# A change to a kernel

A Trainium2 kernel in Tile. Each change is traced through the code before it is run; then its result is given, and at the end why.

## The inputs

From the reference program:

~~~python
kernel_name = 'mk_macaron_d2_jaxref_r4_c1d1af'
~~~

The reference program's inputs, by name, type and shape:

~~~text
L0_attn_x: float32 [8, 1024, 256]
L0_attn_Wqkv_w: float32 [768, 256]
L0_attn_Wqkv_b: float32 [768]
L0_attn_out_w: float32 [256, 256]
L0_attn_out_b: float32 [256]
L0_attn_gamma_raw: float32 [16]
L0_ffn_w_gate: float32 [704, 256]
L0_ffn_w_up: float32 [704, 256]
L0_ffn_w_down: float32 [256, 704]
L1_attn_w_q: float32 [256, 256]
L1_attn_w_k: float32 [256, 256]
L1_attn_w_v: float32 [256, 256]
L1_attn_w_o: float32 [256, 256]
L1_attn_gate: float32 [16]
L1_attn_memories: float32 [4, 16, 16, 16]
L1_attn_memory_norms: float32 [4, 16, 16]
L1_ffn_W1: float32 [1024, 256]
L1_ffn_b1: float32 [1024]
L1_ffn_W2: float32 [256, 1024]
L1_ffn_b2: float32 [256]
~~~

## The kernel

This version passes the check below. Parts that the changes do not touch are left out, as marked.

~~~python
from contextlib import ExitStack
from types import SimpleNamespace
import concourse.bass as bass
import concourse.tile as tile
from concourse import mybir
from concourse.masks import make_identity
from concourse._compat import with_exitstack
F32 = mybir.dt.float32
F32R = mybir.dt.float32r
I32 = mybir.dt.int32
AF = mybir.ActivationFunctionType
ALU = mybir.AluOpType
AX = mybir.AxisListType
PSUM = bass.MemoryType.PSUM
P = 128
D = 256
H = 16
HD = 16
HT = 8
G = 4
TG = G * P
# ... lines 22 to 24 left out
FP4_MAGIC = 2.0**22 - 64.0
FP4_LEAST = 1.25 * FP4_MAGIC
# ... lines 27 to 54 left out
):
    nc = tc.nc
    NB, S, _ = x.shape
    NG = NB * S // TG
    GB = S // TG
    CB = S // P
    NI = w_gate.shape[0]
# ... lines 62 to 66 left out
    NHALF = NI // 2
    NW = 2 * NI // P
    x_v = x.rearrange("b s d -> (b s) d").rearrange("(g t p) d -> g p t d", t=G, p=P)
    out_v = out.rearrange("b s d -> (b s) d").rearrange("(g t p) d -> g p t d", t=G, p=P)
    const = ctx.enter_context(tc.tile_pool(name="const", bufs=1))
    xpool = ctx.enter_context(tc.tile_pool(name="xpool", bufs=1))
    xn_pool = ctx.enter_context(tc.tile_pool(name="xn_pool", bufs=1))
    ln_pool = ctx.enter_context(tc.tile_pool(name="ln_pool", bufs=2))
# ... lines 75 to 85 left out
    quarters = [(w_gate, 0), (w_up, 0), (w_gate, NHALF), (w_up, NHALF)]
    def load_rows(eng, n0, n1):
        at, end = n0 * P, n1 * P
        while at < end:
            (w, row), off = quarters[at // NHALF], at % NHALF
            n = min(NHALF - off, end - at)
# ... lines 92 to 105 left out
    X = []
    for g in range(NG):
        xg = xpool.tile([P, G, D], F32, name=f"x_{g}")
        X.append(xg)
# ... lines 110 to 116 left out
    wd_n = raw.tile([P, 2, NI], F32, name="wd_n")
    for g in range(1, NG):
        nc.sync.dma_start(out=X[g], in_=x_v[g])
# ... lines 120 to 147 left out
    ones = const.tile([P, P], F32, name="ones")
    nc.gpsimd.memset(ones, 1.0)
    tri = const.tile([P, P], F32, name="tri")
    nc.gpsimd.affine_select(
        out=tri, in_=ones, pattern=[[1, P]], compare_op=ALU.is_ge, fill=0.0, base=0,
# ... lines 153 to 155 left out
    nc.gpsimd.affine_select(
        out=blk8, in_=ones[:, 0:HT], pattern=[[-HD, HT]], compare_op=ALU.is_ge, fill=0.0, base=0,
# ... lines 158 to 164 left out
    nc.vector.tensor_reduce(
        pm, blk8.rearrange("p (h e) -> p e h", e=2), AX.X, ALU.add
# ... lines 167 to 169 left out
        def pin(ins):
            e = ins.ins.engine
            if e in last:
                tc.add_manual_dep(
                    ins.ins, last[e].name,
                    mybir.DependencyInfo(
                        mybir.DependencyClass.NoSync, mybir.DependencyReason.DATA
                    ),
                    reason="order",
                )
            if not loose:
                last[e] = ins.ins
            return ins
# ... lines 183 to 189 left out
    pin, behind = order_keeper()
    def tile_stats(xt, mv):
        st = ln_pool.tile([P, 6], F32, tag="ln_s1", name="ln_s1")
        pin(nc.vector.bn_stats(out=st, in_=xt))
        pin(nc.vector.bn_aggr(out=mv, in_=st))
    def norm_terms(mv, r, b):
        n = mv.shape[1]
        va = ln_pool.tile([P, n], F32, tag="ln_va", name="ln_va", bufs=1)
        def seed():
            pin(nc.vector.tensor_scalar(va, mv[:, :, 1], LN_EPS, None, ALU.add))
# ... lines 200 to 204 left out
            pin(nc.vector.tensor_scalar(b, mv[:, :, 0], -1.0, None, ALU.mult))
# ... lines 206 to 211 left out
    def statistics(sizes, dues):
        mv = ln_pool.tile([P, NG * G, 2], F32, tag="ln_mv", name="ln_mv")
        lr = ln_pool.tile([P, NG * G], F32, tag="ln_r", name="ln_r")
        lb = ln_pool.tile([P, NG * G], F32, tag="ln_b", name="ln_b")
        def work(g0, size):
            out = []
            for n in range(G * g0, G * (g0 + size)):
                out.append(lambda n=n: tile_stats(X[n // G][:, n % G, :], mv[:, n, :]))
            n = slice(G * g0, G * (g0 + size))
            terms = []
            def term(k):
                if not terms:
                    terms.extend(norm_terms(mv[:, n, :], lr[:, n], lb[:, n]))
# ... lines 225 to 228 left out
        for size in sizes:
            size = min(size, NG - g0)
# ... lines 231 to 238 left out
            begun, g0 = due, g0 + size
        def advance(u):
            for share in plan.get(u, ()):
                share()
        def normalize(dst, g, only=None, pin=lambda ins: ins, apart=False):
            def centred(j):
                n = G * g + j
                pin(
                    nc.scalar.activation(
                        dst[:, j, :], X[g][:, j, :], AF.Identity, bias=lb[:, n : n + 1]
                    )
                )
            def scaled(j):
                n = G * g + j
                pin(
                    nc.scalar.activation(
                        dst[:, j, :], dst[:, j, :], AF.Copy, scale=lr[:, n : n + 1]
                    )
                )
            tiles = range(G) if only is None else (only,)
            if apart:
                for j in tiles:
                    centred(j)
            for j in tiles:
                if not apart:
                    centred(j)
                scaled(j)
        return SimpleNamespace(
            mv=mv, lr=lr, first=first, advance=advance, normalize=normalize
        )
# ... lines 269 to 275 stand in the diff
            (GB + 3, 3, 4, NG), [max(0, G * (g - GB) - 3) for g in range(NG)]
        ),
    }
    begun = {}
    def begin(kind, left):
        if kind not in begun:
            ln = statistics(*PLANS[kind])
            begun[kind] = [ln, list(ln.first)]
        ln, shares = begun[kind]
        for _ in range(-(-len(shares) // left)):
            shares.pop(0)()
        if left == 1:
            xn = xn_pool.tile([P, G, D], F32, tag="xn", name="xn")
            ln.normalize(xn, 0)
            begun[kind] = (ln, xn)
    def fp4_scale(v, pool, mul, pin):
        vb = v.rearrange("p (b k) -> p b k", k=16)
        np_, nb, _ = vb.shape
        am = pool.tile([P, nb], F32, tag="q_am", name="q_am")[:np_]
        pin(nc.vector.tensor_reduce(am, vb, AX.X, ALU.max, apply_absolute_value=True))
        sc = pool.tile([P, nb], F32, tag="q_sc", name="q_sc")[:np_]
        pin(nc.vector.tensor_scalar(sc, am, -1.0 / 6.0, -1e-12, ALU.mult, ALU.min))
        rs = pool.tile([P, nb], F32, tag="q_rs", name="q_rs")[:np_]
        pin(nc.vector.tensor_scalar(rs, sc, -FP4_TIE, None, ALU.mult))
        pin(nc.vector.reciprocal(rs, rs))
        pin(mul.tensor_tensor(vb, vb, rs[:, :, None].to_broadcast([np_, nb, 16]), ALU.mult))
        return sc
    def fp4_round(v, sc, pool, mul, pin):
        vb = v.rearrange("p (b k) -> p b k", k=16)
        np_, nb, _ = vb.shape
        mg = pool.tile([P, nb * 16], F32, tag="q_mg", name="q_mg")[:np_]
        nc.scalar.activation(mg, v, AF.Abs, scale=FP4_MAGIC)
        pin(nc.vector.scalar_tensor_tensor(v, mg, FP4_LEAST, v, ALU.max, ALU.add))
        pin(nc.vector.scalar_tensor_tensor(v, mg, FP4_LEAST, v, ALU.max, ALU.subtract))
        pin(mul.tensor_tensor(vb, vb, sc[:, :, None].to_broadcast([np_, nb, 16]), ALU.mult))
    def transpose_group(src, dst, psum, tag, both_act=False, pin=lambda ins: ins):
        for k in range(2):
            pt = psum.tile([P, TG], F32, tag=tag, name="pt")
            for j in range(G):
                pin(
                    nc.tensor.transpose(
                        pt[:, j * P : (j + 1) * P], src[:, j, k * P : (k + 1) * P], ident
                    )
                )
            if k == 0 or both_act:
                nc.scalar.copy(dst[:, k, :], pt)
            else:
                pin(nc.vector.tensor_copy(dst[:, k, :], pt))
    def fp4_first(xn, mg, pool):
        v = xn.rearrange("p t d -> p (t d)")
        vb = v.rearrange("p (b k) -> p b k", k=16)
        nb = G * D // 16
        wide = [P, nb, 16]
        am = pool.tile([P, nb], F32, tag="q0_am", name="q_am")
        pin(nc.vector.tensor_reduce(am, vb, AX.X, ALU.max, apply_absolute_value=True))
        sc = pool.tile([P, nb], F32, tag="q0_sc", name="q_sc")
        pin(nc.vector.tensor_scalar(sc, am, -1.0 / 6.0, -1e-12, ALU.mult, ALU.min))
        rs = pool.tile([P, nb], F32, tag="q0_rs", name="q_rs")
# ... lines 334 to 345 stand in the diff
    with (
        tc.tile_pool(name="prep_ps", bufs=2, space=PSUM, side="right") as prep_ps,
        tc.tile_pool(name="prep_pq", bufs=1, space=PSUM, side="right") as prep_pq,
        tc.tile_pool(name="prep_q", bufs=2, side="right") as prep_q,
    ):
        qp0 = prep_pq.tile([P, 2, 512], F32, name="qp0")
        mg0 = prep_pq.tile([P, 1024], F32, name="mg0")
        mg1 = prep_pq.tile([P, 1024], F32, name="mg1")
        A0.dec = w_a0.tile([P, 4, 4, P], F32, name="dec")
        A0.gq = w_a0.tile([P, 2, P], F32, name="gq")
        A0.gk = w_a0.tile([P, H], F32, name="gk")
        A0.gs = w_a0.tile([P, 2], F32, name="gs")
        ea = prep_q.tile([P, H + 2], F32, name="ea", bufs=1)
        def log_decays():
            pin(nc.scalar.activation(gsig, gsig, AF.Sigmoid))
            pin(nc.scalar.activation(ea, A0.lng, AF.Abs))
            pin(nc.scalar.activation(ea, ea, AF.Exp, scale=-1.0))
            pin(nc.scalar.activation(ea, ea, AF.Ln, bias=1.0))
        ii = prep_q.tile([P, P], I32, name="ii", bufs=1)
        df = prep_q.tile([P, P], F32, name="df", bufs=1)
        nc.gpsimd.iota(ii, pattern=[[1, P]], base=0, channel_multiplier=-1)
        nc.gpsimd.tensor_copy(df, ii)
        nc.gpsimd.tensor_scalar(df, df, 0.0, 1.0, ALU.max, ALU.mult)
        ii2 = prep_q.tile([P, P], I32, name="ii2", bufs=1)
        tf = prep_q.tile([P, P], F32, name="tf", bufs=1)
        nc.gpsimd.iota(ii2, pattern=[[1, P]], base=1, channel_multiplier=0)
        nc.gpsimd.tensor_copy(tf, ii2)
        ii3 = prep_q.tile([P, 1], I32, name="ii3", bufs=1)
        sf = prep_q.tile([P, 1], F32, name="sf", bufs=1)
        nc.gpsimd.iota(ii3, pattern=[[0, 1]], base=P - 1, channel_multiplier=-1)
        nc.gpsimd.tensor_copy(sf, ii3)
        def factors():
            pin(nc.vector.scalar_tensor_tensor(A0.lng, A0.lng, 0.0, ea, ALU.min, ALU.subtract))
            pin(nc.scalar.activation(A0.gk, A0.lng[:, 0:H], AF.Exp, scale=sf))
            pin(nc.scalar.activation(A0.gs, A0.lng[:, H : H + 2], AF.Exp, scale=float(P)))
            for m in range(2):
                pin(
                    nc.scalar.activation(
                        A0.gq[:, m, :], tf, AF.Exp, scale=A0.lng[:, H + m : H + m + 1]
                    )
                )
        def decays(heads):
            for h in heads:
                pin(
                    nc.scalar.activation(
                        A0.dec[:, h % HT // 2, h // HT * 2 + h % 2, :], df, AF.Exp,
                        scale=A0.lng[:, h : h + 1],
                    )
                )
        def scale_part(v, bank, at, cuts):
# ... lines 396 to 399 left out
            pin(nc.vector.tensor_reduce(am, vb, AX.X, ALU.max, apply_absolute_value=True))
# ... lines 401 to 404 left out
            sc = prep_q.tile([P, nb], F32, tag="q_sc", name="q_sc", bufs=3)
            pin(nc.scalar.copy(sc, sp))
            out = []
            for b0, b1 in zip(cuts, cuts[1:]):
# ... lines 409 to 414 left out
                def magnitude(mg, part=part):
                    nm = 16 * (part.stop - part.start)
                    pin(
                        nc.scalar.activation(
                            mg[:, :nm], v[:, 16 * part.start : 16 * part.stop], AF.Abs,
                            scale=FP4_MAGIC,
                        )
                    )
                def round_part(mg, part=part, wide=wide):
                    vp = v[:, 16 * part.start : 16 * part.stop]
                    mg = mg[:, : 16 * wide[1]]
                    for op in (ALU.add, ALU.subtract):
                        pin(nc.vector.scalar_tensor_tensor(vp, mg, FP4_LEAST, vp, ALU.max, op))
                    pin(
                        nc.gpsimd.tensor_tensor(
                            vb[:, part], vb[:, part], sc[:, part, None].to_broadcast(wide),
# ... lines 431 to 433 left out
                out.append((magnitude, round_part))
# ... lines 435 to 437 left out
        def weights_turn(n0, n1):
            pts = []
            for k in range(2):
# ... lines 441 to 448 left out
                pts.append(pt)
# ... lines 450 to 453 left out
        ln = statistics(*PLANS["start"])
# ... lines 455 to 459 left out
        for share in ln.first:
            share()
        xn = xn_pool.tile([P, G, D], F32, tag="xn", name="xn")
        ln.normalize(xn, 0, pin=pin, apart=True)
        round_a(mg0)
        copied_a = weights_turn(0, 3)
        round_b(mg1)
        factors()
        decays(range(0, 3))
        ((mag_x, round_x),) = scale_part(
            xn.rearrange("p t d -> p (t d)"), 0, 128, (0, G * D // 16)
        )
        decays(range(3, 8))
        mag_x(mg0)
        copied_a()
        copied_b = weights_turn(3, 6)
        (mag_c, round_c), (mag_d, round_d) = scale_part(rows(6, NW), 1, 128, (0, 48, 80))
        decays(range(8, 12))
        mag_c(mg1)
        copied_b()
        round_x(mg0)
        mag_d(mg0)
        decays(range(12, H))
        for k in range(2):
            pt = prep_ps.tile([P, TG], F32, tag="pt", name="pt")
            for j in range(G):
                pin(
                    nc.tensor.transpose(
                        pt[:, j * P : (j + 1) * P], xn[:, j, k * P : (k + 1) * P], ident
                    )
                )
            pin(nc.scalar.copy(xt_0[:, k, :], pt))
        round_c(mg1)
        copied_c = weights_turn(6, 9)
# ... lines 494 to 499 stand in the diff
        wd_sc[c] = fp4_scale(wd_n[:, c, :], raw, nc.gpsimd, pin)
    def prep_down(c):
        fp4_round(wd_n[:, c, :], wd_sc.pop(c), raw, nc.gpsimd, pin)
    def prep_down_turn(ps, tag):
        for i, (k0, kn) in enumerate(DCH):
            pt = ps.tile([P, D], F32, tag=tag, name="ptd")
            for c in range(2):
                pin(
                    nc.tensor.transpose(
                        pt[:kn, c * P : (c + 1) * P], wd_n[:, c, k0 : k0 + kn], ident
                    )
                )
            pin(nc.scalar.copy(wd[:kn, i, :], pt[:kn, :]))
    def load_a0():
        A0.wqkv = w_a0.tile([P, 2, 3 * D], F32, name="wqkv")
        A0.ow = w_a0.tile([P, 2, D], F32, name="ow")
        A0.bq = w_a0.tile([P, 2], F32, name="bq")
        A0.bk = w_a0.tile([P, 2], F32, name="bk")
        A0.bv = w_a0.tile([P, D], F32, name="bv")
        A0.ob = w_a0.tile([P, D], F32, name="ob")
        nc.sync.dma_start(out=A0.bv, in_=wqkv_b[2 * D : 3 * D].partition_broadcast(P))
        nc.sync.dma_start(out=A0.ob, in_=out_b.partition_broadcast(P))
        A0.bqp = w_a0.tile([P, 2, 2], F32, name="bqp")
        nc.sync.dma_start(out=A0.wqkv, in_=wqkv_t.rearrange("(k p) n -> p k n", p=P))
        nc.sync.dma_start(out=A0.ow, in_=out_w_t.rearrange("(k p) n -> p k n", p=P))
        nc.sync.dma_start(out=A0.bq, in_=wqkv_b[0:D].rearrange("(m p) -> p m", p=P))
        nc.sync.dma_start(out=A0.bk, in_=wqkv_b[D : 2 * D].rearrange("(m p) -> p m", p=P))
    def prep_decay(r):
        for me in range(4):
# ... lines 529 to 535 left out
    def prep_ternary(w, raw_w, prep, ps, tag):
# ... lines 537 to 540 left out
        def sums():
            pin(
                nc.vector.tensor_reduce(
                    ab, raw_w.rearrange("p k n -> p (k n)"), AX.X, ALU.add,
# ... lines 545 to 547 left out
        def total():
            pa = ps.tile([P, 1], F32, tag=tag, name="pa")
            pin(nc.tensor.matmul(pa, lhsT=ones, rhs=ab, start=True, stop=True))
            pin(nc.vector.tensor_scalar(rc, pa, 1.0 / (P * n), 1e-8, ALU.mult, ALU.max))
            pin(nc.vector.reciprocal(rc, rc))
        def rounded(q):
# ... lines 554 to 558 left out
            pin(
                nc.vector.scalar_tensor_tensor(
                    w[:, part, :].rearrange("p k n -> p (k n)"), wf, 0.5, lo,
                    ALU.is_gt, ALU.subtract,
# ... lines 563 to 576 left out
                    memb[:, c, :, e, :], mem_d[:, c], pm[:, e : e + 1], 1.0, ALU.mult, ALU.mult
                )
        nc.gpsimd.memset(nrmb, 0.0)
        nc.gpsimd.memset(dblk, 0.0)
        for c in range(2):
            nc.gpsimd.tensor_copy(dblk[:, c, c * HT : (c + 1) * HT], blk8)
            for m in range(NM):
                nc.gpsimd.tensor_scalar(
                    nrmb[:, c, :, c, m, :], blk8.rearrange("p (r e) -> p r e", e=2),
                    nrm_d[:, c, m : m + 1], 1.0, ALU.mult, ALU.mult,
                )
        nc.vector.tensor_scalar(gneg, gsig, -1.0, 1.0, ALU.mult, ALU.add)
        nc.vector.tensor_copy(
            gsr.rearrange("p r c e -> p c r e"),
            gsig.rearrange("p (c r e) -> p c r e", c=2, e=2),
        )
    def ffn_fp4(prepare, after):
        with ExitStack() as st:
            lnp = st.enter_context(tc.tile_pool(name="f0_ln", bufs=2))
            hp = st.enter_context(tc.tile_pool(name="f0_h", bufs=3))
            ps_t = st.enter_context(tc.tile_pool(name="f0_pt", bufs=2, space=PSUM))
            ps_h = st.enter_context(tc.tile_pool(name="f0_ph", bufs=2, space=PSUM))
            ps_o = st.enter_context(tc.tile_pool(name="f0_po", bufs=1, space=PSUM))
            ps_q = st.enter_context(tc.tile_pool(name="f0_pq", bufs=1, space=PSUM))
            xts, hs, hts = {}, {}, {}
            raw_w_stack, raw_w = ExitStack(), {}
            ln, xts[0] = begun.pop("fp4")
            qp = ps_q.tile([P, 1024], F32, name="qp")
            def norm(g, tiles):
                if 0 in tiles:
# ... lines 607 to 612 stand in the diff
            def scale(v, pool, at):
                vb = v.rearrange("p (b k) -> p b k", k=16)
                _, nb, _ = vb.shape
                am, sp = qp[:, at : at + nb], qp[:, at + nb : at + 2 * nb]
                pin(nc.vector.tensor_reduce(am, vb, AX.X, ALU.max, apply_absolute_value=True))
                pin(nc.vector.tensor_scalar(sp, am, -1.0 / 6.0, -1e-12, ALU.mult, ALU.min))
                rs = pool.tile([P, nb], F32, tag="q_rs", name="q_rs")
                pin(nc.vector.tensor_scalar(rs, sp, -FP4_TIE, None, ALU.mult))
                pin(nc.vector.reciprocal(rs, rs))
                sc = pool.tile([P, nb], F32, tag="q_sc", name="q_sc")
                copies.append(lambda: pin(nc.scalar.copy(sc, sp)))
                pin(
                    nc.gpsimd.tensor_tensor(
                        vb, vb, rs[:, :, None].to_broadcast([P, nb, 16]), ALU.mult
                    )
                )
                return sc
            def magnitudes(v, mg):
                pin(nc.scalar.activation(mg, v, AF.Abs, scale=FP4_MAGIC))
            def round_(v, sc, mg):
                for op in (ALU.add, ALU.subtract):
                    pin(nc.vector.scalar_tensor_tensor(v, mg, FP4_LEAST, v, ALU.max, op))
                vb = v.rearrange("p (b k) -> p b k", k=16)
                pin(
                    nc.gpsimd.tensor_tensor(
                        vb, vb, sc[:, :, None].to_broadcast(list(vb.shape)), ALU.mult
                    )
                )
            def turn_products(xn):
                xt = lnp.tile([P, 2, TG], F32, tag="xt", name="xt")
                pts = []
                for k in range(2):
# ... lines 645 to 651 left out
                    pts.append(pt)
# ... lines 653 to 656 left out
            def products(i, q, of_up, ps):
                g, j = divmod(i, G)
                for k in range(2):
                    pin(
                        nc.tensor.matmul(
                            ps,
                            lhsT=xts[g][:, k, j * P : (j + 1) * P],
                            rhs=wgu[:, k, (2 * q + of_up) * NHALF : (2 * q + of_up + 1) * NHALF],
# ... lines 665 to 668 left out
            def gated(h, q, pg, pu):
                sg = hp.tile([P, NHALF], F32, tag="sg", name="sg")
                pin(nc.scalar.activation(sg, pg, AF.Silu))
                pin(
                    nc.vector.tensor_tensor(
                        h[:, q * NHALF : (q + 1) * NHALF], sg, pu, ALU.mult
                    )
                )
            def turn(i):
                h, _ = hs.pop(i)
                ht = hp.tile([P, len(DCH), P], F32, tag="ht", name="ht", bufs=HT_BUFS)
# ... lines 680 to 689 left out
            def down(i, ps=ps_o, tag="po"):
                g, j = divmod(i, G)
                ht = hts.pop(i)
# ... lines 693 to 701 left out
                        )
                    )
                pin(
                    nc.vector.scalar_tensor_tensor(
                        X[g][:, j, :], po, 0.5, X[g][:, j, :], ALU.mult, ALU.add
                    )
                )
            def prepared(i):
                if i in (1, 3):
                    prep_down_scale(i // 2)
                elif i in (2, 4):
                    prep_down(i // 2 - 1)
                if i == DOWN:
                    raw_stack.close()
                    load_a0()
                if i % G == 3 and i < 5 * G and i > G:
                    prep_decay(i // G - 1)
                for k, i0 in enumerate((7, 27)):
                    w = (w1, w2)[k]
                    if i == i0:
                        pool = raw_w_stack.enter_context(tc.tile_pool(name="raw_w", bufs=1))
                        raw_w[0] = pool.tile(list(w.shape), F32, name="raw_w")
                        nc.sync.dma_start(
                            out=raw_w[0], in_=(w1_t, w2_t)[k].rearrange("(k p) n -> p k n", p=P)
                        )
                        raw_w[1] = prep_ternary(w, raw_w[0], pool, ps_t, "pt")
                    if i0 < i <= i0 + 16 and i % G == i0 % G:
                        raw_w[1][(i - i0) // G - 1]()
                    if i == i0 + 16:
                        raw_w_stack.close()
# ... lines 732 to 740 stand in the diff
                    copied()
                for q in range(2):
                    if i < NT:
                        pg = ps_h.tile([P, NHALF], F32, tag="pg", name="pg", bufs=1)
                        pu = ps_h.tile([P, NHALF], F32, tag="pu", name="pu")
                        products(i, q, 0, pg)
                        if q == 1 and j == 3 and ahead:
                            xts[g + 1], copied = turn_products(xts[g + 1][0])
                        products(i, q, 1, pu)
                        gated(h, q, pg, pu)
# ... lines 751 to 778 stand in the diff
                        )
                    ln.advance(i)
                    if NT - 18 <= i < NT - 2:
                        begin(after, NT - 2 - i)
                if prepare and i == DOWN:
                    prep_down_turn(ps_t, "pt")
                if prepare and i < DOWN + 3:
                    k = 2 * (i - DOWN)
                    for n in range(max(k, 0), min(k + 2, i - 2)):
                        down(n, *((ps_t, "pt") if n % 2 else ()))
                elif 0 <= i - 3 < NT:
                    down(i - 3)
                if prepare:
                    prepared(i)
    def ffn_ternary(last, after=None):
        with ExitStack() as st:
            lnp = st.enter_context(tc.tile_pool(name="f1_ln", bufs=2))
            hp = st.enter_context(tc.tile_pool(name="f1_h", bufs=2))
            tp = st.enter_context(tc.tile_pool(name="f1_t", bufs=4))
            ps_t = st.enter_context(tc.tile_pool(name="f1_pt", bufs=2, space=PSUM))
            ps_h = st.enter_context(tc.tile_pool(name="f1_ph", bufs=4, space=PSUM))
            ps_o = st.enter_context(tc.tile_pool(name="f1_po", bufs=2, space=PSUM))
            xns, xts, hs = {}, {}, {}
            ln, xns[0] = begun.pop("ternary")
            loose.append("ternary")
            def norm(g):
                xn = xn_pool.tile([P, G, D], F32, tag="xn", name="xn")
                for j in range(G):
                    n = G * g + j
                    pin(
                        nc.vector.tensor_scalar(
                            xn[:, j, :], X[g][:, j, :], ln.mv[:, n, 0:1], ln.lr[:, n : n + 1],
                            ALU.subtract, ALU.mult,
# ... lines 812 to 814 left out
            def biased(j, g):
                xj = X[g][:, j, :]
                pin(nc.vector.tensor_tensor(xj, xj, b2h, ALU.add))
            def norm_turn(g):
                xn = xns.pop(g)
                xh = lnp.tile([P, 2, TG], F32R, tag="xh", name="xh")
                xl = lnp.tile([P, 2, TG], F32R, tag="xl", name="xl")
                for k in range(2):
# ... lines 823 to 828 left out
                    pin(
                        nc.vector.tensor_tensor(
                            xl[:, k, :], pt, xh[:, k, :].bitcast(F32), ALU.subtract
                        )
                    )
                xts[g] = (xh, xl)
            def hidden(g, between):
                xh, xl = xts.pop(g)
                hh = hp.tile([P, NF, TG], F32R, tag="hh", name="hh")
                hl = hp.tile([P, NF, TG], F32R, tag="hl", name="hl")
                for f in range(NF):
# ... lines 840 to 852 left out
                    pin(
                        nc.vector.tensor_tensor(
                            hl[:, f, :], hf, hh[:, f, :].bitcast(F32), ALU.subtract
# ... lines 856 to 861 left out
                hs[g] = (hh, hl)
            def down(g):
                hh, hl = hs.pop(g)
                for j in range(G):
# ... lines 866 to 875 left out
                    pin(
                        nc.vector.scalar_tensor_tensor(
                            X[g][:, j, :], po, 0.5, X[g][:, j, :], ALU.mult, ALU.add
                        )
                    )
                    if last and g == NG - 1:
                        nc.sync.dma_start(out=out_v[g][:, j, :], in_=X[g][:, j, :])
                if last and g < NG - 1:
                    nc.sync.dma_start(out=out_v[g], in_=X[g])
            for g in range(NG + 2):
                between = []
                if g < NG:
                    norm_turn(g)
                    if g + 1 < NG:
                        between.append(lambda: norm(g + 1))
                    between.append(lambda: ln.advance(g))
                    if after and g >= NG - 6:
                        between.append(lambda: begin(after, NG - g))
                if 0 <= g - 1 < NG:
# ... lines 895 to 898 left out
                if 0 <= g - 2 < NG:
                    down(g - 2)
            loose.pop()
    def score_products(pin, kt, qz, sc, r):
        rows = slice(32 * r, 32 * r + 32)
        for m in range(2):
            pin(
                nc.tensor.matmul(
                    sc[:, m, :], lhsT=kt[rows, m, :], rhs=qz[rows, m], start=True, stop=True
                )
            )
    def weigh_score(pin, sc, weight, ap):
        at = ap.tile([P, 4, P], F32, tag="at", name="at")
        pin(
            nc.vector.tensor_tensor(
                at, sc.rearrange("p m (e t) -> p (m e) t", e=2), weight, ALU.mult
# ... lines 915 to 917 left out
    def spaced_values(pool):
        out = []
        for n in range(4):
            vz = pool.tile([P, HT, 3, HD], F32, name=f"vz_{n}")
            nc.gpsimd.memset(vz[:, :, 1, :], 0.0)
            out.append(vz)
# ... lines 924 to 937 left out
        after = sp.tile([P, 2, 2, HD], F32, tag="state", name="state")
# ... lines 939 to 989 left out
    def attn_decay(after):
        with ExitStack() as st:
            lnp = st.enter_context(tc.tile_pool(name="a0_ln", bufs=2))
# ... lines 993 to 997 left out
            ps_s = st.enter_context(tc.tile_pool(name="a0_ps", bufs=4, space=PSUM))
            ps_m = st.enter_context(tc.tile_pool(name="a0_pm", bufs=2, space=PSUM))
            xns, proj, state, chunk, ys = {}, {}, {}, {}, {}
            ln, xns[0] = begun.pop("decay")
            vzs = spaced_values(vp)
            later = []
            def norm(g):
                xn = xn_pool.tile([P, G, D], F32, tag="xn", name="xn")
                ln.normalize(xn, g)
                xns[g] = xn
            def norm_turn(g):
                xt = lnp.tile([P, 2, TG], F32, tag="xt", name="xt")
                transpose_group(xns.pop(g), xt, ps_b, "pb", both_act=True, pin=pin)
                qz = lnp.tile([P, 2, 2, TG], F32, tag="qz", name="qz")
                qg = lnp.tile([P, 2, TG], F32, tag="qg", name="qg")
                kt = lnp.tile([P, 2, TG], F32, tag="kt", name="kt")
                proj[g] = (xt, qz, qg, kt)
            def project(g, m, of_q, ps=ps_b, tag="pb"):
# ... lines 1016 to 1019 left out
                if not of_q:
                    nc.scalar.activation(
                        kt[:, m, :], pp, AF.Identity, bias=A0.bk[:, m : m + 1], scale=QK_SCALE
                    )
                    return
                for e in range(2):
                    nc.scalar.activation(
                        qz[:, m, e, :], pp, AF.Identity,
                        bias=A0.bqp[:, e, m : m + 1], scale=pm[:, e : e + 1],
# ... lines 1029 to 1040 left out
                later.append(decayed)
# ... lines 1042 to 1083 left out
            n = NG * G
            for i in range(n + 3):
                if i == 0:
                    norm_turn(0)
                    for m in range(2):
                        for of_q in (True, False):
                            project(0, m, of_q, ps_s, "sc")
# ... lines 1091 to 1094 left out
                if i < n and j == 0:
                    pin(
                        nc.gpsimd.tensor_tensor(
                            X[g], X[g], A0.ob[:, None, :].to_broadcast([P, G, D]), ALU.add
                        )
                    )
                if 0 <= a < n:
# ... lines 1102 to 1105 left out
                    for r in range(4):
                        sc = ps_s.tile([P, 2, 2 * P], F32, tag="sc", name="sc")
                        score_products(pin, kt[:, :, cols], qz[:, :, :, cols], sc, r)
                        scs.append(sc)
                if 0 <= b < n:
                    vz_b, ats, before, qg_b = chunk.pop(b)
# ... lines 1112 to 1118 left out
                    ys[b] = yt
                if 0 <= a < n:
                    ats = [weigh_score(pin, scs[r], A0.dec[:, r], ap) for r in range(4)]
                    before = state.pop(a, None)
                    if kd is not None:
                        pst = ps_m.tile([P, 2, 2, HD], F32, tag="pm", name="pst")
                        state_products(pin, kd, vz, pst)
                        kept = None
                        if before is not None:
                            kept = sp.tile([P, 2, 2, HD], F32, tag="kept", name="kept")
                            pin(
                                nc.vector.tensor_tensor(
                                    kept, before,
                                    A0.gs[:, :, None, None].to_broadcast([P, 2, 2, HD]),
                                    ALU.mult,
                                )
                            )
                        state[i] = state_update(pin, pst, kept, sp)
                    chunk[a] = (vz, ats, before, qg)
                ahead = i < n and g + 1 < NG
                if ahead and j == 0:
                    norm_turn(g + 1)
                if i < n:
                    keys(i)
                    if ahead:
                        project(g + 1, j // 2, j % 2 == 0)
                    if j == 3 and g + 2 < NG:
                        norm(g + 2)
                    ln.advance(i)
                if n - 16 <= i < n - 4:
# ... lines 1149 to 1157 stand in the diff
                    yt = ys.pop(c)
                    po = ps_m.tile([P, D], F32, tag="pm", name="po")
                    whole(
                        pin, po,
                        [(yt[:, m, :], A0.ow[:, m, :]) for m in range(2)],
                    )
                    def added(po=po, xc=X[c // G][:, c % G, :]):
                        pin(nc.vector.tensor_tensor(xc, po, xc, ALU.add))
                    later.insert(0, added)
            settle()
    def attn_memory(after):
        with ExitStack() as st:
            lnp = st.enter_context(tc.tile_pool(name="a1_ln", bufs=2))
            bp = st.enter_context(tc.tile_pool(name="a1_b", bufs=GB + 2))
            cp = st.enter_context(tc.tile_pool(name="a1_c", bufs=2))
            ap = st.enter_context(tc.tile_pool(name="a1_at", bufs=5))
            sp = st.enter_context(tc.tile_pool(name="a1_s", bufs=3))
            vp = st.enter_context(tc.tile_pool(name="a1_v", bufs=1))
            ps_s = st.enter_context(tc.tile_pool(name="a1_ps", bufs=4, space=PSUM))
            ps_n = st.enter_context(tc.tile_pool(name="a1_pn", bufs=1, space=PSUM))
            xns, proj, sums, mix, state, chunk, ys = {}, {}, {}, {}, {}, {}, {}
            ksum, carry = {}, {}
            vzs = spaced_values(vp)
            ln, xns[0] = begun.pop("memory")
            NR = 4 * 2 * NM * 2
            NQ = NR + H
            def bank(n, shape, name):
                return ps_n.tile(shape, F32, tag=f"b{n}", name=name)
            def norm(g):
                xn = xn_pool.tile([P, G, D], F32, tag="xn", name="xn")
                ln.normalize(xn, g)
                xns[g] = xn
            def norm_turn(g, banks, both_act=True):
                xt = bp.tile([P, 2, TG], F32, tag="xt", name="xt")
                xn = xns.pop(g)
# ... lines 1193 to 1207 left out
            def project(g, m, of_q, pp):
# ... lines 1209 to 1213 left out
                ee = lnp.tile([P, TG], F32, tag="ee", name="ee")
                nc.scalar.activation(ee, pp, AF.Relu, scale=-1.0)
                nc.scalar.activation(ee, ee, AF.Exp, scale=-1.0)
# ... lines 1217 to 1226 left out
            def running_sum(g, m):
                sk = proj[g][2]
                kc = lnp.tile([P, TG], F32, tag=f"kc_{m}", name="kc", bufs=1)
                pin(
                    nc.vector.tensor_tensor_scan(
                        kc, ones[:, 0:1].to_broadcast([P, TG]), sk[:, m, :],
# ... lines 1233 to 1236 left out
                if (g + 1) % GB:
                    carry[m] = lnp.tile([P, 1], F32, tag=f"carry_{m}", name="carry")
                    nc.gpsimd.tensor_copy(carry[m], kc[:, TG - 1 : TG])
            def divisors(g, pr):
                xt, sq, sk = proj[g]
                for c in range(2):
                    nrm = nrmb[:, c].rearrange("p r c m e -> p (r c m e)")
                    for n, (w, q) in enumerate(
                        ((nrm[:, 0:32], sq[:, c, :]), (nrm[:, 32:64], sq[:, c, :]),
                         (dblk[:, c, :], ksum.pop((g, c))))
# ... lines 1247 to 1262 left out
            def weigh(b):
                gs_ = [sums.pop(b * GB + n) for n in range(GB)]
# ... lines 1265 to 1268 left out
                def total():
# ... lines 1270 to 1273 left out
                    pin(nc.vector.tensor_scalar(sb, ones[:NR, :], tot, None, ALU.mult))
# ... lines 1275 to 1279 left out
                def exponents():
                    mx = cp.tile([P, 8, 2], F32, tag="mx", name="mx")
                    pin(
                        nc.vector.tensor_reduce(
                            mx, lv.rearrange("p a m e -> p a e m"), AX.X, ALU.max
                        )
                    )
                    pin(
                        nc.vector.tensor_tensor(
                            lv, lv, mx[:, :, None, :].to_broadcast(wide), ALU.subtract
# ... lines 1290 to 1292 left out
                def shares():
                    sm = cp.tile([P, 8, 2], F32, tag="sm", name="sm")
                    pin(
                        nc.vector.tensor_reduce(
                            sm, lv.rearrange("p a m e -> p a e m"), AX.X, ALU.add
# ... lines 1298 to 1315 left out
            def keys(i, at):
# ... lines 1317 to 1342 left out
                for e in range(2):
                    nc.scalar.activation(
                        qz[:, :, e, :], sq[:, :, cols], AF.Copy, scale=pm[:, e : e + 1]
# ... lines 1346 to 1371 left out
            n = NG * G
            clamps = []
            held = {}
            for i in range(n + 5):
# ... lines 1376 to 1378 left out
                if i == 0:
                    waiting, late = [], []
                    for u in range(min(GB + 1, NG)):
                        norm_turn(u, (2, 3), False)
                        while late:
                            running_sum(*late.pop(0))
                        if u < GB and u + 1 < NG:
                            xns[u + 1] = xn_pool.tile([P, G, D], F32, tag="xn", name="xn")
                        for v in range(G if u < GB else 1):
                            pp = ps_s.tile([P, TG], F32, tag="sc", name="pq" if v % 2 else "pk")
                            waiting.append((project(u, v // 2, v % 2 == 1, pp), u, v))
                            if u < GB and u + 1 < NG:
                                nv = G * (u + 1) + v
                                pin(
                                    nc.vector.tensor_scalar(
                                        xns[u + 1][:, v, :], X[u + 1][:, v, :],
                                        ln.mv[:, nv, 0:1], ln.lr[:, nv : nv + 1],
                                        ALU.subtract, ALU.mult,
                                    )
                                )
                            if len(waiting) > 1 or u == GB:
                                elu, *at_ = waiting.pop(0)
                                elu()
                                if at_ == [u, 2]:
                                    late.append((u, 1))
                                elif at_[1] % 2 == 0:
                                    running_sum(at_[0], at_[1] // 2)
                        if u:
                            if waiting and waiting[0][1] == u - 1:
                                waiting.pop(0)[0]()
# ... lines 1409 to 1415 left out
                    if NG == GB:
                        clamps += divisors(NG - 1, bank(0, [P, TG], "pr"))
                    while clamps:
                        clamps.pop(0)()
# ... lines 1420 to 1427 left out
                def scored(r):
                    if 0 <= a < n:
                        scs[r] = ps_s.tile([P, 2, 2 * P], F32, tag="sc", name="sc")
# ... lines 1431 to 1472 left out
                divide = j == 3 and t < NG
                if divide:
                    clamps += divisors(t, bank(3, [P, TG], "pr"))
                if 0 <= a < n:
# ... lines 1477 to 1483 left out
                    before = state.pop(a, None)
                    if kd is not None:
                        grown = sp.tile([P, 2, 2, HD], F32, tag="state", name="state")
                        for e_ in range(2):
                            nc.scalar.activation(
                                grown[:, :, e_, :], pst[:, :, e_, :], AF.Copy,
                                scale=pm[:, e_ : e_ + 1],
# ... lines 1491 to 1494 left out
                if "sum" in held:
                    running_sum(*held.pop("sum"))
                if i < n and i % CB == 1:
                    mixing[3]()
                if i < n:
                    ln.advance(i)
# ... lines 1501 to 1513 left out
                if 0 <= d < n:
                    y = ys.pop(d).rearrange("p (m h) i -> p m (h i)", m=2)
                    for m in range(2):
                        pin(nc.tensor.transpose(pyt[:, m, :], y[:, m, :], ident))
                if 0 <= c < n:
                    nt, mo_c, rw_c = chunk.pop(c)
# ... lines 1520 to 1540 left out
                if clamps:
                    clamps.pop(0)()
# ... lines 1543 to 1546 left out
                if i < n and last < NG:
# ... lines 1548 to 1553 left out
                def output():
                    yt = ys.pop(e)
                    po = bank(1, [P, D], "po")
                    whole(pin, po, [(yt[:, m, :], wo[:, m, :]) for m in range(2)])
                    xe = X[e // G][:, e % G, :]
# ... lines 1559 to 1567 left out
                if i < n and j == 2 and t + 1 < NG:
# ... lines 1569 to 1577 left out
                if i < n and j == 1 and t + 1 < NG:
# ... lines 1579 to 1582 left out
    attn_decay("fp4")
# ... lines 1584 to 1633 left out
~~~

## The check

Each version is built for the chip and then run in the instruction-level simulator with its race detector on. The run must end, and the outputs must be finite and agree with the reference within bounds. A version can fail by a data race, a semaphore race, a deadlock, NaN or inf, wrong values, a read of memory that it has not written, or a refusal by the build. The simulator fills memory that was never written with NaN and refuses most reads of bytes that still belong to an earlier tile. Tile gives a tile its slot at its first write; tiles of one tag take their slots in the order in which the code first writes them, while other ready work may be reordered; a deadlock over slots is found when the kernel is built. The race detector takes semaphore waits and drains, with what follows from them, as order. Queue order serves between TensorE's matmuls and transposes, except in the row-tile case below; on another engine it does not order a compute instruction's write after an earlier compute instruction's read, whatever the distance. It also counts as data races, when nothing orders them, two engines on one PSUM bank and 32-partition quadrant, reads included; two matmuls from different row tiles of one tiling mode into one bank and quadrant; and two Pool instructions in which different Q7 cores both read or both write the same 16 partitions, the cores being counted from each operand's start partition. A wait on an engine's compute instruction covers its earlier compute instructions. Most reads of SBUF or PSUM bytes last written under another tensor's name are refused, padding included.

## Change 1, to the kernel above

~~~diff
--- before.py
+++ after.py
@@ -269,7 +269,7 @@
     NT = NG * G
     PLANS = {
         "start": ((2, 1, 1, 4, 4, 4), [max(0, G * (g - 1)) for g in range(NG)]),
-        "fp4": ((2, 4, 4, 4, 2), [max(0, G * (g - 1)) for g in range(NG)]),
+        "fp4": ((2, 1, 1, 4, 4, 4), [max(0, G * (g - 1)) for g in range(NG)]),
         "decay": ((2, 2, 4, 4, 4), [max(0, G * g - 5) for g in range(NG)]),
         "ternary": ((2, 2, 4, 4, 4), [max(0, g - 1) for g in range(NG)]),
         "memory": (
@@ -334,12 +334,13 @@
         pin(nc.vector.tensor_scalar(rs, sc, -FP4_TIE, None, ALU.mult))
         pin(nc.vector.reciprocal(rs, rs))
         nc.gpsimd.tensor_tensor(vb, vb, rs[:, :, None].to_broadcast(wide), ALU.mult)
-        nc.scalar.activation(mg, v, AF.Abs, scale=FP4_MAGIC)
+        def magnitudes():
+            nc.scalar.activation(mg, v, AF.Abs, scale=FP4_MAGIC)
         def round_it():
             for op in (ALU.add, ALU.subtract):
                 pin(nc.vector.scalar_tensor_tensor(v, mg, FP4_LEAST, v, ALU.max, op))
             nc.gpsimd.tensor_tensor(vb, vb, sc[:, :, None].to_broadcast(wide), ALU.mult)
-        return round_it
+        return magnitudes, round_it
     wgu = w_f0.tile([P, 2, 2 * NI], F32, name="wgu")
     xt_0 = raw.tile([P, 2, TG], F32, name="xt_0")
     wd = w_f0.tile([P, len(DCH), D], F32, name="wd")
@@ -494,6 +495,7 @@
         round_d(mg0)
         copied_c()
         weights_turn(9, NW)()
+        pin(nc.scalar.activation(ea[:, 0:1], ones[:, 0:1], AF.Silu))
         begun["fp4"] = (ln, xt_0)
     wd_sc = {}
     def prep_down_scale(c):
@@ -607,6 +609,7 @@
                     xts[g] = xn_pool.tile([P, G, D], F32, tag="xn", name="xn")
                 for n in tiles:
                     ln.normalize(xts[g], g, n, pin)
+            halves = []
             copies = []
             DOWN = 5
             HT_BUFS = DOWN if prepare else 3
@@ -732,9 +735,22 @@
                 if i == 44:
                     with behind():
                         prep_memory()
+            xn1 = lnp.tile([P, G, D], F32, tag="xn1", name="xn1", bufs=1)
+            for j in range(G):
+                n = G + j
+                pin(
+                    nc.vector.tensor_scalar(
+                        xn1[:, j, :], X[1][:, j, :], ln.mv[:, n, 0:1], ln.lr[:, n : n + 1],
+                        ALU.subtract, ALU.mult,
+                    )
+                )
+            v1 = xn1.rearrange("p t d -> p (t d)")
+            sc1 = fp4_scale(v1, lnp, nc.gpsimd, pin)
+            xts[1] = (xn1,)
             for i in range(NT + 3):
                 g, j = divmod(i, G)
                 ahead = g + 1 < NG
+                quantize = ahead and g > 0
                 h = hp.tile([P, NI], F32, tag="h", name="h") if i < NT else None
                 if i == 0 and not prepare:
                     xts[0], copied = turn_products(xts[0])
@@ -751,28 +767,42 @@
                     if q == 0:
                         if copies:
                             copies.pop(0)()
-                        if i < NT and j == 1 and ahead:
+                        if i < NT and j == 1 and quantize:
                             norm(g + 1, (2,))
                     elif i < NT and j == 3 and ahead:
                         copied()
-                    if 0 < i <= NT and q == (1 if j == 3 else 0):
+                    if 0 < i < NT and q == (1 if j == 3 else 0):
                         magnitudes(hs[i - 1][0], qp[:, 0:NI])
-                if i < NT and ahead and j < 2:
+                    if i == NT - 1:
+                        half = h[:, q * NHALF : (q + 1) * NHALF]
+                        halves.append((half, scale(half, hp, NI + q * NHALF // 8)))
+                    if i == NT:
+                        if q == 1:
+                            copies.pop(0)()
+                        half, sc = halves.pop(0)
+                        mg = qp[:, q * NHALF : (q + 1) * NHALF]
+                        magnitudes(half, mg)
+                        round_(half, sc, mg)
+                if i == 0:
+                    mg = lnp.tile([P, G * D], F32, tag="q_mg", name="q_mg", bufs=1)
+                    magnitudes(v1, mg)
+                    round_(v1, sc1, mg)
+                if i < NT and quantize and j < 2:
                     norm(g + 1, ((0, 1), (3,))[j])
-                if i < NT and j == 2 and ahead:
+                if i < NT and j == 2 and quantize:
                     copies.pop(0)()
                     xn, sc = xts[g + 1]
                     v = xn.rearrange("p t d -> p (t d)")
                     mg = lnp.tile([P, G * D], F32, tag="q_mg", name="q_mg", bufs=1)
                     magnitudes(v, mg)
                     round_(v, sc, mg)
-                if 0 < i <= NT:
+                if 0 < i < NT:
                     round_(*hs[i - 1], qp[:, 0:NI])
                 if 0 <= i - 2 < NT:
                     turn(i - 2)
                 if i < NT:
-                    hs[i] = (h, scale(h, hp, NI))
-                    if j == 1 and ahead:
+                    hs[i] = (h, scale(h, hp, NI) if i < NT - 1 else None)
+                    if j == 1 and quantize:
                         xn = xts[g + 1]
                         xts[g + 1] = (
                             xn, scale(xn.rearrange("p t d -> p (t d)"), lnp, NI + 88)
@@ -1149,9 +1179,11 @@
                     begin(after, n - 4 - i)
                 if i == n - 3:
                     mg = lnp.tile([P, 2, TG], F32, tag="kt", name="mg")
-                    round_it = fp4_first(
+                    magnitudes, round_it = fp4_first(
                         begun["fp4"][1], mg.rearrange("p k n -> p (k n)"), cp
                     )
+                if i == n - 2:
+                    magnitudes()
                 if i == n - 1:
                     round_it()
                 if 0 <= c < n:
~~~

### Trace

1. The diff, hunk by hunk.
- `PLANS["fp4"]` becomes `(2, 1, 1, 4, 4, 4)`: the grouping of the statistics.
- `fp4_first` returns `magnitudes` and `round_it`: the Abs pass on `mg` is deferred.
- The prep block gains a Silu activation into `ea[:, 0:1]`.
- `halves = []` is added.
- A prologue is added: `xn1` (`lnp`, tag `xn1`, bufs 1, 4 KiB), `fp4_scale` in `lnp` (tags `q_am`, `q_sc`, `q_rs`), and `xts[1] = (xn1,)`. `quantize = ahead and g > 0` is added too.
- The loop body: group 1 is rounded at `i == 0`, and the last `h` is scaled at `NT-1` and rounded at `NT` by halves in `qp`.
- `attn_decay`: `magnitudes()` runs at `n - 2`.

2. Sizes. The cuts `(0, 48, 80)` on `rows(6, NW)` give 80 blocks of 16, or 5 rows of 256, so NW = 11, NI = 704 and NHALF = 352. This agrees with the constant `NI + 88`, since 704/8 = 88. Both plans sum to 16, so NG is taken as 16 and NT = 64.

3. The plan. Are the statistics of each group ready before its normalisation? The dues are 0, 0, 4, 8, 12 and so on. The first block covers groups 0 and 1, and group 1 was formerly normalised from `i = 0`, ahead of `ln.advance(0)`. Its terms were therefore ready on entry. Group 2 is normalised from i = 4 (g = 1, j = 0), its due. The same sizes and dues serve the "start" plan through this same function. `down` changes group g only from about i = 4g + 3, after its statistics. The lines that spread shares are left out, but the new list equals one they already handle. Closed.

4. Prologue operands. `tensor_scalar` takes `X[1][:, j, :]` and two `[P, 1]` F32 scalars, with subtract then mult. `n = G + j` gives 4 to 7, inside group 1. The former pair of activations added the bias -mean, then multiplied by `lr`, with a rounding at each step. The new form rounds at the same two places, so the FP4 input does not drift. All of `xn1` (4 × 256 columns) is written before `fp4_scale` reads it. X[1] is read in traced order before `down(4)` changes it, and Tile keeps that write behind the read.

5. `fp4_scale(v1, lnp, nc.gpsimd, pin)`. There are nb = 64 blocks. Reduction, scale, -FP4_TIE, reciprocal and multiply use the formulas of `scale`, with SBUF instead of `qp`. The Pool multiply touches only SBUF. It adds no entry to `copies`, because `sc` is written directly. `q_sc` and `q_rs` in `lnp` have two slots each with the same [P, 64] shape as later. Group 2's `sc` is first written at i = 6, long after `sc1` was used at i = 0. No slot cycle arises.

6. Group 1 in the loop. At i = 0, `mg` (tag `q_mg`) is allocated, written by Abs over all 1024 columns and read by `round_`. At i = 0 to 2 `quantize` is false, so neither `norm(1)` nor the two-element unpack of `xts[1]` runs. At i = 3, q = 1, `turn_products(xts[g + 1][0])` takes `xn1`, already rounded, and `copied()` follows in the same iteration. The tuple of one is enough.

7. Does `copies` stay aligned? At i = 0 one entry is appended, and i = 1, q = 0 pops it. At i = 1 only the `h` entry is appended; i = 2 pops it, and the extra pop is guarded by `quantize`. At i = 5 two are appended (`h`, then x). At i = 6, q = 0 pops `h` and the j = 2 pop takes x. At i = 63, q = 0 pops the entry of h(62) before the new scales are traced. The two halves append two; i = 64 pops the first at q = 0 through `if copies` and the second at q = 1. The queue ends empty.

8. `qp` columns at the end. The half at q = 0 uses am 704..725 and sp 726..747. The half at q = 1 starts at 704 + 44 = 748: am 748..769, sp 770..791. Could half 1 overwrite something still needed? The sp of h(62) was 748..791, and its copy is traced earlier in i = 63, so the write waits on that read. The magnitudes of h(62) occupy 0..703, disjoint. At i = 64, Abs writes 0..351 and then 352..703, each read by its own `round_` right after. The second range crosses column 512; each range goes through Vector and Scalar instructions whose bank order Tile supplies. `round_` has one PSUM tensor input (`mg`) beside SBUF `v`, within the Vector rule.

9. Completeness of h(63). `gated` writes half q before `scale(half, ...)` in that trip, and 352/16 = 22 blocks, so block boundaries match the whole-row version. Both halves are rounded at i = 64. `magnitudes` and `round_` under `0 < i < NT` now skip i = 64, so `hs[63] = (h, None)` is never unpacked into them. `turn(63)` at i = 65 discards the second member. h(62) is still rounded at i = 63. In `hp` (bufs 3), `q_sc` needs at most h(62) and the two halves. No cycle.

10. Scopes. `halves`, `sc`, `mg` and `n` are locals of `ffn_fp4`; `scale` and `norm` have their own `sc` and `n`, and the copy lambda captures the former inside `scale`. No late binding goes wrong.

11. The Silu line reads `ones[:, 0:1]`, filled by memset, and writes `ea`. The last reader of `ea` is `factors()`, traced earlier on Vector, so Tile makes the write wait. Nothing reads `ea` afterwards. The Trainium skill's page on activation LUTs says a switch of table sets costs about 2.7 µs, so the line only moves a load earlier.

12. `fp4_first` split. Is the deferred first write of `mg` (tag `kt`) a hazard? The last real `kt` is allocated by `norm_turn(15)` at i = 56. At i = 62 `mg` gets its first write, and no later `kt` tile is waiting behind it. The Pool multiply on `v` at 61 precedes Abs at 62, and the rounding at 63 reads a full `mg`. `begun["fp4"][1]` exists since i = n - 5 (left = 1). The `cp` tags `q0_sc` have no later competitor shown. Closed.

13. The xn slot (bufs 1). Group 0 is turned at i = 0 or in the prep; the next holder is group 2 at i = 4, then turned at i = 7. Group 1 no longer uses it, so pressure falls. At i = 61 `begin` takes it after group 15 was turned at i = 59.

14. Space. Growth in `lnp` is 4096 bytes for `xn1` plus 512 for `q_am`, 4.5 KiB per partition in both FFN calls. PSUM does not grow. Several pool and weight allocations are left out, so the total cannot be formed, and this remains the open risk.

15. Weighing. Tags, queue entries, columns and values all close. The riskiest new access is the half-1 scale write into `qp` columns 748..791 at i = 63, closed by the earlier `copies.pop(0)()` at q = 0. The remaining doubt is the SBUF total. The forecast is a pass.

Verdict before the run: it passes the check (chance of passing: 87 in 100).

### Result

The version passed the check. It also gave the right result on a Trainium2 chip.

## Why change 1 passed

A near version read memory that it had not written, or went out of bounds:

~~~text
RuntimeError: Attempt to read data for sbuf tensor q_sc_4504 (id: 658) accessed memory that's potentially conflicting with
  - q_sc_4402 (line 625, id: 644)
~~~

From that version to this one:

~~~diff
--- before.py
+++ after.py
@@ -778,4 +778,6 @@
                         halves.append((half, scale(half, hp, NI + q * NHALF // 8)))
                     if i == NT:
+                        if q == 1:
+                            copies.pop(0)()
                         half, sc = halves.pop(0)
                         mg = qp[:, q * NHALF : (q + 1) * NHALF]
~~~

The tightest place is the last hidden tile. At `i == NT - 1` two calls of `scale(half, hp, ...)` each append a copy from `sp` to `sc`. The general `if q == 0: if copies: copies.pop(0)()` runs one copy per trip, so at `i == NT` it serves only the first half. `if q == 1: copies.pop(0)()` issues the second copy before `round_(half, sc, mg)` multiplies by that `sc`.

The near version lacks exactly those two lines. There the Pool multiply of the second half reads an `sc` whose copy would be traced only at the q = 0 pop of the next trip. The bytes still belong to an earlier tile of the tag. The message says so: `q_sc_4504` read while conflicting with `q_sc_4402`. Likely these are the second half's scale and that of the tile three `q_sc` tiles earlier in `hp` (bufs 3), h(61); the message gives tile names, ids and line 625 (the `sc` tile in `scale`), not the trips.

The deciding rule comes from the message and the check: most reads of bytes that still belong to an earlier tile are refused, this Pool multiply's read of `sc` among them. In the code, `sc` gets its bytes only when the queued lambda is called. The near version on a chip: not run; by the code it would scale by stale bytes.

The trace in hindsight. The forecast was right. Step 7 decided it: it walked the queue, found two entries appended at i = 63, and matched them to the pops at i = 64, "the second at q = 1". That is the line whose absence breaks the near version. Step 8's columns recount correctly: 704..747 for half 0, 748..791 for half 1. Step 15 ranked the `qp` overwrite as riskiest, while the near run points to the queue count of step 7. Step 3 rested partly on left-out plan lines, and step 14 left the SBUF total open; the built and passing version settles both for this case, as does the correct chip result.

To carry over. When a change splits one unit of work into several that each queue a deferred copy, count appends against pops trip by trip and check that each copy is issued before the first read of the tile it fills.
